# A change to a kernel

A Trainium2 kernel in raw Bass. Each change is traced through the code before it is run; then its result is given, and at the end why.

## The inputs

The reference program's inputs, by name, type and shape:

~~~text
x: float32 [4096, 128]
adj: float32 [4096, 4096]
L0_gnn_kernel: float32 [128, 128]
L0_gnn_bias: float32 [128]
L0_gnn_beta: float32 [4096]
L1_gnn_H_v: float32 [128, 1]
L2_gnn_W: float32 [128, 256]
L2_gnn_b: float32 [128]
L3_gnn_Wq: float32 [128, 128]
L3_gnn_bq: float32 [128]
L3_gnn_Wk: float32 [128, 128]
L3_gnn_bk: float32 [128]
L3_gnn_Wv: float32 [128, 128]
L3_gnn_bv: float32 [128]
L3_gnn_Ws: float32 [128, 128]
L3_gnn_bs: float32 [128]
L3_gnn_Wb: float32 [384, 1]
~~~

## The kernel

This version passes the check below. Parts that the changes do not touch are left out, as marked.

~~~python
from contextlib import ExitStack
import numpy as np
import concourse.bass as bass
from concourse import mybir
F32 = mybir.dt.float32
BF16 = mybir.dt.bfloat16
I32 = mybir.dt.int32
ALU = mybir.AluOpType
ACT = mybir.ActivationFunctionType
AX = mybir.AxisListType
P = 128
N = 4096
T = N // P
NB = 8
BW = N // NB
TB = BW // P
NQ = 4
MQ = T // NQ
SEEN = 2 * (NQ - 1)
H = 4
C = P // H
NC = N // P
QC = 4
QW = QC * P
HALF = QC // 2
NP = N // QW
QUADS = T * NP
NBUF = 3
STEPS = -(-QUADS // NBUF)
BEHIND = NBUF + 1
ZERO_ROW = NB * P * T * TB
FT = 8
EPS = 1e-5
NEG = -1e30
HIGH = 1e30
LOW = 0.1 * NEG
TINY = 1e-30
SCALE = float(np.float32(1.0) / np.float32(np.sqrt(C)))
def build(nc, x, adj_rows, k0, b0, beta, hv, w2, b2, wq, bq, wkvs, bkvs, wb, out, h1_table, h2_table, kv_table,
          adj_table, mask_table):
    ctx = ExitStack()
    with ctx:
        def sb(name, shape, dt=F32):
            return ctx.enter_context(nc.sbuf_tensor(name, shape, dt))
        def sem(name):
            return ctx.enter_context(nc.semaphore(name))
        x_sb = sb("x_sb", [P, T, P])
# ... lines 48 to 61 left out
        bq_sb = sb("bq_sb", [P, 1])
        wkvs_sb = sb("wkvs_sb", [P, 3 * P])
        bkvs_bc = sb("bkvs_bc", [P, 3 * P])
        wb_bc = sb("wb_bc", [P, 3 * P])
        hv_bc = sb("hv_bc", [P, P])
        h_t = sb("h_t", [P, 2, P + 1])
        hT = sb("hT", [P, 2, P])
        aggT = sb("aggT", [P, BW])
        totals = {k: sb(f"totals{k}", [P, T + 1, n]) for k, n in ((1, 1), (3, H))}
        tops = {k: sb(f"tops{k}", [P, T + 1, n]) for k, n in ((1, 1), (3, H))}
        rden = sb("rden", [P, FT, H])
        some = sb("some", [P, FT, H])
        zed = sb("zed", [P, FT, 1])
        unread = sb("unread", [P, MQ // 2 * TB, P], BF16)
        tiny = sb("tiny", [P, 1])
        half_neg = sb("half_neg", [P, 1])
        work = sb("work", [P, 31240])
        tri = sb("tri", [P, P], BF16)
        ones_b = sb("ones_b", [P, P], BF16)
        iota_s = sb("iota_s", [P, P, T], BF16)
        iota_c = sb("iota_c", [P, NC, T], BF16)
        iota_m = sb("iota_m", [P, T], BF16)
        iota_p = sb("iota_p", [P, 1])
        gate = sb("gate", [P, TB, T])
        iota_j = sb("iota_j", [P, TB, NP])
# ... lines 87 to 132 left out
        e1 = e[:, :, 0, :]
        eT = work[:, 12800:14848].rearrange("p (c h n) -> p c h n", c=QC, h=H)
        kT = work[:, 14848:15360]
        outT, hmean, sm = (work[:, 15360 + P * n:15360 + P * n + P] for n in range(3))
        qs = work[:, 16384:16768].rearrange("p (b n) -> p b n", b=NBUF)
        mk = work[:, 16768:17536].bitcast(BF16).rearrange("p (b n) -> p b n", b=NBUF)
        junk = work[:, 24704:24832]
        kvrow = work[:, 24832:25344].rearrange("p (b f) -> p b f", b=2)
        acc = work[:, 25344:29568].rearrange("p (t f) -> p t f", t=T + 1)
        fin = work[:, 6656:10752].rearrange("p (v t f) -> p v t f", v=4, t=FT)
        qT = work[:, 20480:24704]
        xr = h_sb
        ps = ctx.enter_context(nc.psum_tensor("ps", [P, 8, 512], F32))
        ld = sem("ld")
        iotas = sem("iotas")
        flag_ready = sem("flag_ready")
        slot_seen = sem("slot_seen")
        place_done = sem("place_done")
        place_read = sem("place_read")
        coded_ready = sem("coded_ready")
        list_done = sem("list_done")
        list_read = sem("list_read")
        link_i = sem("link_i")
        link_t = sem("link_t")
        link_l = sem("link_l")
# ... lines 158 to 172 left out
        link_e = {k: sem(f"link_e{k}") for k in (1, 2, 3)}
# ... lines 174 to 189 left out
        stat_done2 = sem("stat_done2")
        qs_ready = sem("qs_ready")
        mk_ready = sem("mk_ready")
        mk_free = sem("mk_free")
        mk_stored = [sem(f"mk_stored{b}") for b in range(NBUF)]
        mk_all = sem("mk_all")
        kT_done = sem("kT_done")
        kT_out = sem("kT_out")
        s_done = sem("s_done")
        s_read = sem("s_read")
        oT_out = sem("oT_out")
        o_done = sem("o_done")
        z_ready = sem("z_ready")
        ez_ready = sem("ez_ready")
        fin_out = sem("fin_out")
        cst = sem("cst")
        block = ctx.enter_context(nc.Block())
        stat_done = [sem(f"stat_done{k}") for k in range(2)]
        ln_ready = sem("ln_ready")
        var_ready = sem("var_ready")
        std_ready = sem("std_ready")
        ht_ready = [sem(f"ht_ready{k}") for k in range(4)]
        tr_done = {k: sem(f"tr_done{k}") for k in (0, 2, 3)}
        hT_ready = {k: sem(f"hT_ready{k}") for k in (0, 2, 3)}
        proj_done = {k: sem(f"proj_done{k}") for k in (0, 2, 3)}
        post_done = [sem(f"post_done{k}") for k in range(4)]
# ... lines 216 to 235 left out
        NLD = 16
        def wait(eng, s, value):
            if isinstance(value, int) and value <= 0:
                return
            eng.wait_ge(s, value)
        def settle(eng):
            eng.nop(nofuse=True)
        def each_tile(eng, body, n=T):
            body(0, 0)
            body(1, 1)
            with eng.Fori(1, n // 2) as i:
                body(2 * i, 0)
                body(2 * i + 1, 1)
        def overlapped(eng, head, tail, n=T):
            head(0, 0)
            head(1, 1)
            tail(0, 0)
            head(2, 0)
            tail(1, 1)
            with eng.Fori(1, n // 2 - 1) as i:
                head(2 * i + 1, 1)
                tail(2 * i, 0)
                head(2 * i + 2, 0)
                tail(2 * i + 1, 1)
            head(n - 1, 1)
            tail(n - 2, 0)
            tail(n - 1, 1)
        class Quad:
            def __init__(self, turn, b):
                self.turn, self.b, self.q = turn + b // NBUF, b % NBUF, NBUF * turn + b
            def ahead(self, n):
                turn = self.turn + (self.b + n) // NBUF if (self.b + n) // NBUF else self.turn
                return Quad(turn, (self.b + n) % NBUF)
        def each_quad(eng, body):
            last = eng.value_load(stepsi[0:1, 0:1], min_val=1, max_val=STEPS)
            with eng.Fori(0, last) as i:
                for b in range(NBUF):
                    body(Quad(i, b))
            return last
        def adj_loaded(eng, k, g):
            eng.wait_ge(ac_full[k][g.b], 16 * (g.turn + 1))
        def nodes_gathered(eng, k, g):
            eng.wait_ge(hg_full[k][g.b], 16 * QC * (g.turn + 1))
        def quad_value(eng, table, q, most):
            return eng.value_load(table[0:1, bass.ds(q, 1)], min_val=0, max_val=most)
        class Link:
            def __init__(self, dve, s, per, turn=0):
                self.dve, self.s, self.per, self.base, self.n = dve, s, per, per * turn, 0
            def __call__(self, ins):
                self.n += 1
                assert self.n <= self.per
                ins.then_inc(self.s, 1)
                self.dve.wait_ge(self.s, self.base + self.n)
                settle(self.dve)
            def end(self):
                assert self.n == self.per, self.n
        @block.sync
        def _(sp):
            sp.dma_start(x_sb[:, :, :], x.rearrange("(t p) f -> p t f", p=P)).then_inc(ld, 16)
            for dst, src in ((k0_sb[:, :], k0), (w2_sb[:, :, :], w2.rearrange("(a f) o -> f a o", a=2)),
                             (hv_bc[:, :], hv.rearrange("f a -> a f").to_broadcast([P, P])),
# ... lines 297 to 303 left out
            for j, (w, b) in enumerate(zip(wkvs, bkvs)):
                sp.dma_start(wkvs_sb[:, j * P:(j + 1) * P], w).then_inc(ld, 16)
                sp.dma_start(bkvs_bc[:, j * P:(j + 1) * P],
                             b.rearrange("(a f) -> a f", a=1).to_broadcast([P, P])).then_inc(ld, 16)
            def block_rows(nb, q):
                return adj_rows[bass.ds(nb * (P * T * TB), P * T * TB), :].rearrange(
                    "(p m t) n -> p m (t n)", p=P, m=T)[:, q * MQ:(q + 1) * MQ, :]
            for q in range(NQ):
                sp.dma_start(ring[:, q, :, :], block_rows(0, q)).then_inc(slot_full[q], 16)
            with sp.Fori(1, NB) as nb:
                for q in range(NQ):
                    sp.wait_ge(slot_used[q] if q < NQ - 1 else agg_done, nb)
                    sp.wait_ge(slot_summed[q], nb)
                    settle(sp)
# ... lines 318 to 325 left out
            def store_rows(k):
                table, row, ready = {1: (h1_table, h_t[:, :, :], post_done[1]),
                                     2: (h2_table, h_t[:, :, 0:P], ht_ready[2]),
                                     3: (kv_table, kvrow, post_done[3])}[k]
                with sp.Fori(0, T // 2) as i:
                    for b in range(2):
                        sp.wait_ge(ready, 2 * i + b + 1)
                        sp.dma_start(table[bass.ds((2 * i + b) * P, P), :], row[:, b, :]).then_inc(row_stored[k][b], 16)
            def adj_read(eng, k, q):
                if k == 3:
                    eng.wait_ge(s_read, H * q + 1)
                else:
                    s, n = {1: (lgT_ready, 1), 2: (pv_done[2], 2)}[k]
                    eng.wait_ge(s, q + n)
            def load_adj(k):
                def load(g):
                    q, b = g.q, g.b
                    if k == 3:
                        sp.dma_start(mk[:, b, :], mask_table[bass.ds(q * P, P), :]).then_inc(ac_full[k][b], 16)
                        return
                    sp.dma_start(ac[:, b, :, :], adj_table[bass.ds(q * P, P), :]
                                 .rearrange("p (c n) -> p c n", c=QC)).then_inc(ac_full[k][b], 16)
                def store_mask(g):
                    sp.wait_ge(mk_ready, g.q + 2)
                    settle(sp)
                    sp.dma_start(mask_table[bass.ds(g.q * P, P), :], mk[:, g.b, :]).then_inc(mk_stored[g.b], 16)
                def mask_stored(g):
                    sp.wait_ge(mk_stored[g.b], 16 * (g.turn + 1))
                    settle(sp)
                    sp.sem_inc(mk_free, 1)
                def step(g):
                    adj_read(sp, k, g.q)
                    load(g.ahead(NBUF - 1))
                    if k == 1:
                        store_mask(g)
                        mask_stored(g)
                for b in range(NBUF - 1):
                    load(Quad(0, b))
                steps = each_quad(sp, step)
                if k == 1:
                    end = Quad(steps, 0)
                    sp.wait_ge(mk_ready, end.q + 2)
                    for n in range(NBUF - 1):
                        sp.dma_start(mask_table[bass.ds((end.q + n) * P, P), :], mk[:, 0, :]).then_inc(mk_all, 16)
                    sp.wait_ge(mk_all, 16 * (NBUF - 1))
                    settle(sp)
                for b in range(NBUF - 1):
                    adj_loaded(sp, k, Quad(steps, b))
                    settle(sp)
            store_rows(1)
            sp.wait_ge(tables_ready, 1)
            sp.wait_ge(ag_all, 1)
            load_adj(1)
            store_rows(2)
            load_adj(2)
            store_rows(3)
            load_adj(3)
            with sp.Fori(0, 4) as i:
                sp.wait_ge(link_e[3], 15 * i + 15)
                sp.dma_start(out[bass.ds(i * (N // 4), N // 4), :].rearrange("(t p) f -> p t f", p=P),
                             x_sb[:, bass.ds(8 * i, 8), :]).then_inc(fin_out, 16)
            sp.wait_ge(fin_out, 64)
        @block.gpsimd
        def _(pool):
            for s in primed:
                pool.sem_inc(s, 1)
            nc.gpsimd.iota(iota_s[:, :, :], [[1, P], [0, T]], 0, 0, True).then_inc(iotas, 1)
            nc.gpsimd.iota(iota_c[:, :, :], [[1, NC], [0, T]], 0, 0, True).then_inc(iotas, 1)
            nc.gpsimd.iota(iota_m[:, :], [[1, T]], 0, 0, True).then_inc(iotas, 1)
            nc.gpsimd.iota(iota_p[:, :], [[1, 1]], 0, 1, True).then_inc(iotas, 1)
            nc.gpsimd.iota(iota_j[:, :, :], [[0, TB], [QW, NP]], 0, 0, True).then_inc(iotas, 1)
            nc.gpsimd.iota(row0[:, :], [[P * T * TB, NB], [1, TB]], -ZERO_ROW, 0, True).then_inc(iotas, 1)
            nc.gpsimd.iota(qnum[:, :], [[P, 3]], 0, 1, True).then_inc(iotas, 1)
            nc.gpsimd.iota(step_at[:, :], [[NBUF, STEPS]], 0, 0, True).then_inc(iotas, 1)
            nc.gpsimd.memset(ones_b[:, :], 1.0).then_inc(iotas, 1)
            nc.gpsimd.memset(tri[:, :], 1.0).then_inc(iotas, 1)
            nc.gpsimd.memset(gate[:, :, :], 1.0).then_inc(iotas, 1)
            pool.wait_ge(iotas, 11)
            nc.gpsimd.memset(gate[:, :, 0:1], 0.0).then_inc(iotas, 1)
            nc.gpsimd.affine_select(out=tri[:, :], in_=tri[:, :], compare_op=ALU.is_gt, fill=0.0,
                                    base=0, pattern=[[1, P]], channel_multiplier=-1).then_inc(iotas, 1)
            nc.gpsimd.memset(ident[:, :], 0.0).then_inc(cst, 1)
            nc.gpsimd.memset(ones[:, :], 1.0).then_inc(cst, 1)
            nc.gpsimd.memset(zeros[:, :], 0.0).then_inc(cst, 1)
            nc.gpsimd.memset(half_neg[:, :], 0.5 * NEG).then_inc(cst, 1)
            pool.wait_ge(cst, 4)
            nc.gpsimd.affine_select(out=ident[:, :], in_=ident[:, :], compare_op=ALU.not_equal, fill=1.0,
                                    base=0, pattern=[[-1, P]], channel_multiplier=1).then_inc(cst, 1)
            nc.gpsimd.memset(node_idx[:, T, :], N).then_inc(padded, 1)
            nc.gpsimd.memset(ag[:, :, :], 0.0).then_inc(padded, 1)
            pool.wait_ge(padded, 2)
            def store_half(q, half, rows):
                pool.dma_start(adj_table[bass.ds(q * P, P), half * HALF * P:(half + 1) * HALF * P]
                               .rearrange("p (c n) -> p c n", c=HALF), rows).then_inc(ag_stored[half], 16)
            for half in range(2):
                store_half(QUADS + BEHIND, half, ag[:, half * HALF:(half + 1) * HALF, :])
# ... lines 422 to 455 left out
            def gather_nodes(k):
                rows, table = {1: (hg1, h1_table), 2: (hg2, h2_table), 3: (kvg, kv_table)}[k]
                def gather(g):
                    q, b = g.q, g.b
                    column = quad_value(pool, quad_col, q, T * NC)
                    nc.gpsimd.tensor_copy(stage[:, b, :], node_idx[:, :, :].rearrange("p t c -> p (t c)")[:, bass.ds(column, QC)]
                                          ).then_inc(staged[k], 1)
                    pool.wait_ge(staged[k], q + 1)
                    settle(pool)
                    for c in range(QC):
                        nc.gpsimd.indirect_dma_start(
                            out=rows[:, b, c, :], out_offset=None, in_=table,
                            in_offset=bass.IndirectOffsetOnAxis(ap=stage[:, b, c:c + 1], axis=0)).then_inc(hg_full[k][b], 16)
                def step(g):
                    pool.wait_ge(pv_done[k], g.q + 2)
                    settle(pool)
                    gather(g.ahead(NBUF - 1))
                pool.wait_ge(tables_ready, 1)
                for b in range(2):
                    pool.wait_ge(row_stored[k][b], 16 * (T // 2))
                for b in range(NBUF - 1):
                    gather(Quad(0, b))
                steps = each_quad(pool, step)
                for b in range(NBUF - 1):
                    nodes_gathered(pool, k, Quad(steps, b))
                    settle(pool)
            pool.wait_ge(pads, 16 * 5)
            for k in (1, 2, 3):
                gather_nodes(k)
        @block.scalar
        def _(act):
            def normalise(k):
                act.wait_ge(var_ready, k + 1)
                nc.scalar.activation(lnw[:, 3, :], lnw[:, 2, :], ACT.Sqrt).then_inc(std_ready, 1)
                act.wait_ge(ln_ready, k + 1)
                def relu(t, b):
                    if k in (0, 2, 3):
                        wait(act, tr_done[k], t - 1)
                    if k == 0:
                        wait(act, ht_copied, t - 1)
                    if k == 1:
                        wait(act, mean_done, t - 1)
                    if k in (1, 2) and not isinstance(t, int):
                        act.wait_ge(row_stored[k][b], 8 * (t - b))
                    nc.scalar.activation(h_t[:, b, 0:P], x_sb[:, t, :], ACT.Relu, bias=nmean[:, bass.ds(t, 1)],
                                         scale=rstd[:, bass.ds(t, 1)]).then_inc(ht_ready[k], 1)
                each_tile(act, relu)
            def use_exp():
                nc.scalar.activation(tiny[:, 0:1], ones[:, 0:1], ACT.Exp)
# ... lines 505 to 523 left out
            def exps1(g):
                q, b = g.q, g.b
                act.wait_ge(mx_ready[1], q + 2)
                act.wait_ge(eT_done[1], q + 1)
                act.wait_ge(pv_read[1], q + 1)
                nc.scalar.activation(alpha[:, b:b + 1], grown[:, b:b + 1], ACT.Exp).then_inc(al_ready[1], 1)
                nc.scalar.activation(e1[:, b, :], ps[:, b, :], ACT.Exp, bias=nbest[:, b:b + 1],
                                     accum_out=part[:, b:b + 1]).then_inc(e_ready[1], 1)
            def mask1(g):
                act.wait_ge(mk_free, g.q + 1)
                nc.scalar.activation(mk[:, g.b, :], ps[:, g.b, :], ACT.Relu, bias=half_neg[:, 0:1],
                                     scale=-1.0).then_inc(mk_ready, 1)
            def turned1(g):
                act.wait_ge(eT_done[1], g.q + 2)
                act.wait_ge(pv_done[1], g.q + 2)
                nc.scalar.activation(eT[:, :, 0, :], ps[:, 3, :].rearrange("p (c n) -> p c n", c=QC),
                                     ACT.Copy).then_inc(eT_out[1], 1)
            def step1(g):
                turned1(g)
                exps1(g.ahead(1))
                mask1(g.ahead(1))
# ... lines 545 to 551 left out
            with act.Fori(0, NB) as nb:
                act.wait_ge(w_done, nb + 1)
                settle(act)
                nc.scalar.activation(aggT[:, :], acc[:, bass.ds(nb * TB, TB), :].rearrange("p t f -> p (t f)"),
                                     ACT.Copy).then_inc(agg_ready, 1)
            normalise(3)
            def keys(g):
                q, b = g.q, g.b
                act.wait_ge(kT_done, q + 2)
                act.wait_ge(s_done, H * q + 1)
                nc.scalar.activation(kT[:, :], ps[:, 0, :], ACT.Copy).then_inc(kT_out, 1)
            grown3, nbest3, alpha3, part3 = (sm[:, 12 * n + 12:12 * n + 24].rearrange("p (b h) -> p b h", b=NBUF)
                                             for n in range(1, 5))
            def exps3(g, heads):
                q, b = g.q, g.b
                if 0 in heads:
                    act.wait_ge(mx_ready[3], q + 2)
                    act.wait_ge(pv_read[3], q + 1)
                    nc.scalar.activation(alpha3[:, b, :], grown3[:, b, :], ACT.Exp, scale=SCALE).then_inc(al_ready[3], 1)
                for h in heads:
                    nc.scalar.activation(e[:, b, h, :], e[:, b, h, :], ACT.Exp, bias=nbest3[:, b, h:h + 1],
                                         scale=SCALE, accum_out=part3[:, b, h:h + 1]).then_inc(e_ready[3], 1)
            def step3(g):
                q = g.q
                for c in (0, 2):
                    act.wait_ge(eT_done[3], QC * q + c + 2)
                    act.wait_ge(pv_done[3], q + 2)
                    nc.scalar.activation(eT[:, c, :, :], ps[:, 5, :].rearrange("p (h n) -> p h n", h=H),
                                         ACT.Copy).then_inc(eT_out[3], 1)
                exps3(g.ahead(1), (0, 1))
                act.wait_ge(pv_done[3], q + 3)
                act.wait_ge(o_done, q + 1)
                nc.scalar.activation(outT[:, :], ps[:, 7, 0:P], ACT.Copy).then_inc(oT_out, 1)
                keys(g.ahead(2))
                exps3(g.ahead(1), (2, 3))
            use_exp()
            keys(Quad(0, 0))
            exps3(Quad(0, 0), range(H))
            keys(Quad(0, 1))
            each_quad(act, step3)
            with act.Fori(0, T // FT) as i:
                act.wait_ge(z_ready, i + 1)
                nc.scalar.activation(zed[:, :, :], zed[:, :, :], ACT.Exp, scale=-1.0).then_inc(ez_ready, 1)
        @block.vector
        def _(dve):
            dve.wait_ge(ld, 16 * NLD)
            dve.wait_ge(cst, 5)
            dve.wait_ge(iotas, 13)
            def row_stats(k, nb):
                for j in range(TB):
                    ins = nc.vector.bn_stats(stats[:, TB * nb + j, :], x_sb[:, TB * nb + j, :])
                ins.then_inc(stat_done[k], 1)
            def moments(k, count):
                if count is not None:
                    dve.wait_ge(stat_done[k], count)
# ... lines 607 to 622 left out
            def node_terms(k):
                def score(t, b):
                    dve.wait_ge(ht_ready[1], t + 1)
                    wait(dve, post_done[1], t)
                    nc.vector.tensor_tensor_reduce(out=junk, in0=h_t[:, b, 0:P], in1=hv_bc[:, :], scale=1.0,
                                                   scalar=0.0, op0=ALU.mult, op1=ALU.add,
                                                   accum_out=h_t[:, b, P:P + 1]).then_inc(post_done[1], 1)
                def features(t, b):
                    dve.wait_ge(ht_ready[k], t + 1)
                    if k == 0:
                        nc.vector.tensor_copy(h_sb[:, t, :], h_t[:, b, 0:P]).then_inc(ht_copied, 1)
                    dve.wait_ge(tr_done[k], t + 1)
                    wait(dve, proj_done[k], t - 1)
                    nc.vector.tensor_copy(hT[:, b, :], ps[:, b, 0:P]).then_inc(hT_ready[k], 1)
                def products(t, b):
# ... lines 638 to 643 left out
                    else:
# ... lines 645 to 648 left out
                        ins = nc.vector.tensor_scalar(qT[:, bass.ds(t * P, P)], ps[:, 4 + b, 0:P], bq_sb[:, 0:1],
                                                      None, ALU.add)
                    ins.then_inc(post_done[k], 1)
                if k == 1:
                    each_tile(dve, score)
                else:
                    overlapped(dve, features, products)
            def seen_of(nb):
                return seen[:, bass.ds(nb % 2, 1), :, :].rearrange("p a t m -> p (a t) m")
            def mark(nb):
                dve.wait_ge(slot_seen, SEEN * nb + SEEN + 1)
                dve.wait_ge(slot_summed[NQ - 1], nb + 1)
                nc.vector.tensor_scalar(flag[:, :, :], seen_of(nb)[:, :, :], 0.0, None, ALU.not_equal).then_inc(flag_ready, 1)
# ... lines 662 to 686 left out
            def code(nb, j):
# ... lines 688 to 692 left out
                nc.vector.tensor_tensor(coded[:, b, 2, :, :], iota_c[:, :, :], chunk[:, j:j + 1, :]
                                        .to_broadcast([P, NC, T]), ALU.is_equal).then_inc(link_t, 1)
                dve.wait_ge(link_t, n + 1)
                nc.vector.tensor_tensor(coded[:, b, 0, :, :], coded[:, b, 2, :, :], iota_m[:, :]
# ... lines 697 to 744 left out
            def reduce_slot(nb, q):
                dve.wait_ge(slot_full[q], 16 * nb + 16 if not isinstance(nb, int) else 16 * (nb + 1))
                if q == 0:
                    dve.wait_ge(deg_done, nb + 1)
                ins = nc.vector.tensor_reduce(degp[:, q, :], ring[:, q, :, :].rearrange("p m n -> p n m"), AX.X, ALU.add)
                if q == NQ - 1:
                    ins = nc.vector.tensor_reduce(seen_of(nb)[:, :, q * MQ:(q + 1) * MQ].rearrange("p t m -> p m t"),
                                        ring[:, q, :, :].rearrange("p m (t n) -> p m t n", t=TB), AX.X, ALU.max,
                                        apply_absolute_value=True)
                ins.then_inc(slot_summed[q], 1)
# ... lines 755 to 811 left out
            def clear(k):
                if k != 2:
                    nc.vector.memset(sm[:, 3:6] if k == 1 else sm[:, 12:24], 0.0)
                    nc.vector.memset(totals[k][:, :, :], 0.0)
                nc.vector.memset(acc, 0.0).then_inc(state_reset[k], 1)
                dve.wait_ge(state_reset[k], 2)
# ... lines 818 to 831 left out
            def maxima(g):
                q, b = g.q, g.b
                old = best[:, (b - 1) % NBUF:(b - 1) % NBUF + 1]
                capped = cap[:, bass.ds(q, 1)]
                dve.wait_ge(lg_done, q + 2)
                link = Link(dve, link_m[1], 2, q)
                link(nc.vector.tensor_reduce(want, ps[:, b, :], AX.X, ALU.max))
                link(nc.vector.scalar_tensor_tensor(best[:, b:b + 1], old, capped, want, ALU.min, ALU.max))
                link.end()
                nc.vector.scalar_tensor_tensor(grown[:, b:b + 1], old, capped, best[:, b:b + 1], ALU.min, ALU.subtract)
                nc.vector.tensor_scalar(nbest[:, b:b + 1], best[:, b:b + 1], -1.0, None, ALU.mult).then_inc(mx_ready[1], 1)
# ... lines 843 to 857 left out
            def wide(v, f=P):
                return v.to_broadcast([P, FT, f])
# ... lines 860 to 878 left out
            def step1(g):
                logits(g.ahead(1))
                maxima(g.ahead(1))
                add_up(g)
            dve.wait_ge(mean_done, T + 1)
            nc.vector.tensor_scalar(hmean, ps[:, 6, 0:P], 1.0 / N, None, ALU.mult).then_inc(post_done[1], 1)
            dve.wait_ge(post_done[1], T + 1)
            clear(1)
            logits(Quad(0, 0))
# ... lines 888 to 895 left out
            def step2(g):
                q, b = g.q, g.b
                t = quad_value(dve, quad_tile, q, T)
                dve.wait_ge(pv_done[2], q + 3)
                settle(dve)
                nc.vector.tensor_tensor(acc[:, t, :], acc[:, t, :], ps[:, b, 0:P], ALU.add).then_inc(pv_read[2], 1)
                dve.wait_ge(pv_read[2], q + 3)
                settle(dve)
# ... lines 904 to 925 left out
            def queries(g):
                q, b = g.q, g.b
                t = 0 if isinstance(q, int) and q == 0 else quad_value(dve, quad_tile, q, T)
                if not isinstance(q, int):
                    dve.wait_ge(s_done, H * q - 2 * H + 1)
                nc.vector.tensor_copy(qs[:, b, :], qT[:, bass.ds(t * P, P)]).then_inc(qs_ready, 1)
            def scores(g, heads):
                q, b = g.q, g.b
                if not isinstance(q, int):
                    dve.wait_ge(eT_done[3], QC * q - QC + 1)
                adj_loaded(dve, 3, g)
                for h in heads:
                    dve.wait_ge(s_done, H * q + h + 2)
                    settle(dve)
                    nc.vector.tensor_tensor_reduce(out=e[:, b, h, :], in0=ps[:, 1 + h, :], in1=mk[:, b, :], scale=1.0,
                                                   scalar=-3.0e38, op0=ALU.subtract, op1=ALU.max,
                                                   accum_out=want3[:, b, h:h + 1]).then_inc(s_read, 1)
            def maxima3(g):
                q, b = g.q, g.b
                old, capped = best3[:, (b - 1) % NBUF, :], cap[:, bass.ds(q, 1)]
                dve.wait_ge(s_read, H * q + H + 1)
                settle(dve)
                link = Link(dve, link_m[3], 1, q)
                link(nc.vector.scalar_tensor_tensor(best3[:, b, :], old, capped, want3[:, b, :], ALU.min, ALU.max))
                link.end()
                nc.vector.scalar_tensor_tensor(grown3[:, b, :], old, capped, best3[:, b, :], ALU.min, ALU.subtract)
                nc.vector.tensor_scalar(nbest3[:, b, :], best3[:, b, :], -SCALE, None, ALU.mult).then_inc(mx_ready[3], 1)
            def turned3(g, c):
                dve.wait_ge(eT_done[3], QC * g.q + c + 2)
                dve.wait_ge(pv_done[3], g.q + 2)
                nc.vector.tensor_copy(eT[:, c, :, :], ps[:, 6, :].rearrange("p (h n) -> p h n", h=H)).then_inc(eT_outd, 1)
            def add_up3(g):
                q, b = g.q, g.b
                t = quad_value(dve, quad_tile, q, T)
                total = totals[3][:, bass.ds(t, 1), :].rearrange("p t h -> p (t h)")
                link = Link(dve, link_u, 2, q)
                dve.wait_ge(al_ready[3], q + 2)
                dve.wait_ge(e_ready[3], H * q + H + 2)
                settle(dve)
                nc.vector.tensor_copy(tops[3][:, bass.ds(t, 1), :].rearrange("p t h -> p (t h)"), best3[:, b, :])
                heads = acc[:, t, :].rearrange("p (h c) -> p h c", h=H)
                nc.vector.tensor_tensor(heads, heads, per_head(alpha3[:, b, :]), ALU.mult)
                link(nc.vector.tensor_tensor(total, total, alpha3[:, b, :], ALU.mult))
                link(nc.vector.tensor_tensor(total, total, part3[:, b, :], ALU.add))
                link.end()
                dve.wait_ge(o_done, q + 2)
                settle(dve)
                nc.vector.tensor_tensor(acc[:, t, :], acc[:, t, :], ps[:, 7, P:2 * P], ALU.add).then_inc(pv_read[3], 1)
                dve.wait_ge(pv_read[3], q + 3)
                settle(dve)
            def finish3(i):
                link = Link(dve, link_e[3], 15, i)
                tiles = bass.ds(FT * i, FT)
                o, dif, prod, more_prod = (fin[:, n, :, :] for n in range(4))
                own = xr[:, tiles, :]
                wide_wb = [wb_bc[:, n * P:(n + 1) * P].rearrange("p (a f) -> p a f", a=1).to_broadcast([P, FT, P])
                           for n in range(3)]
                link(nc.vector.tensor_scalar(rden[:, :, :], totals[3][:, tiles, :], TINY, None, ALU.max))
                link(nc.vector.reciprocal(rden[:, :, :], rden[:, :, :]))
                link(nc.vector.tensor_scalar(some[:, :, :], tops[3][:, tiles, :], 0.5 * LOW, None, ALU.is_gt))
                link(nc.vector.tensor_tensor(rden[:, :, :], rden[:, :, :], some[:, :, :], ALU.mult))
                link(nc.vector.tensor_tensor(o.rearrange("p t (c h) -> p t h c", h=H),
                                             acc[:, tiles, :].rearrange("p t (h c) -> p t h c", h=H),
                                             rden[:, :, :].rearrange("p t (h a) -> p t h a", a=1)
                                             .to_broadcast([P, FT, H, C]), ALU.mult))
                link(nc.vector.tensor_tensor(dif, o, own, ALU.subtract))
                nc.vector.tensor_tensor(prod, o, wide_wb[0], ALU.mult)
                link(nc.vector.tensor_tensor(more_prod, own, wide_wb[1], ALU.mult))
                link(nc.vector.tensor_tensor(prod, prod, more_prod, ALU.add))
                link(nc.vector.tensor_tensor(more_prod, dif, wide_wb[2], ALU.mult))
                link(nc.vector.tensor_tensor(prod, prod, more_prod, ALU.add))
                nc.vector.tensor_reduce(zed[:, :, 0:1].rearrange("p t a -> p (t a)"), prod, AX.X, ALU.add).then_inc(z_ready, 1)
                dve.wait_ge(ez_ready, i + 1)
                settle(dve)
                link(nc.vector.tensor_scalar(zed[:, :, :], zed[:, :, :], -1.0, -1.0, ALU.mult, ALU.add))
                link(nc.vector.reciprocal(zed[:, :, :], zed[:, :, :]))
                link(nc.vector.tensor_tensor(dif, dif, wide(zed[:, :, :]), ALU.mult))
                link(nc.vector.tensor_tensor(o, o, dif, ALU.add))
                link(nc.vector.tensor_tensor(x_sb[:, tiles, :], o, x_sb[:, tiles, :], ALU.add))
                link.end()
            def step3(g):
                scores(g.ahead(1), (0, 1))
                turned3(g, 1)
                scores(g.ahead(1), (2, 3))
                maxima3(g.ahead(1))
                turned3(g, 3)
                queries(g.ahead(2))
                add_up3(g)
            clear(3)
            nc.vector.memset(qT[:, T * P:(T + 1) * P], 0.0)
            queries(Quad(0, 0))
            scores(Quad(0, 0), range(H))
            maxima3(Quad(0, 0))
            queries(Quad(0, 1))
            end = Quad(each_quad(dve, step3), 0)
            dve.wait_ge(e_ready[3], H * end.q + H + 2)
            settle(dve)
            with dve.Fori(0, T // FT) as i:
                finish3(i)
        @block.tensor
        def _(pe):
            mm = nc.tensor.matmul
            pe.wait_ge(cst, 5)
            pe.wait_ge(iotas, 13)
            pe.wait_ge(ld, 16 * NLD)
            def project(k):
                def add_rows(t, b):
                    pe.wait_ge(ht_ready[1], t + 1)
                    mm(ps[:, 6, 0:P], ones[:, :], h_t[:, b, 0:P], start=isinstance(t, int) and t == 0,
                       stop=False).then_inc(mean_done, 1)
                def turn(t, b):
                    pe.wait_ge(ht_ready[k], t + 1)
                    wait(pe, hT_ready[k], t - 1)
                    nc.tensor.transpose(ps[:, b, 0:P], h_t[:, b, 0:P], ident[:, :]).then_inc(tr_done[k], 1)
                def multiply(t, b):
                    pe.wait_ge(hT_ready[k], t + 1)
                    wait(pe, post_done[k], t - 1)
                    got = ps[:, 2 + b, 0:P]
                    if k == 0:
                        ins = mm(got, hT[:, b, :], k0_sb[:, :], start=True, stop=True)
                    elif k == 2:
                        ins = mm(got, hT[:, b, :], w2_sb[:, 0, :], start=True, stop=True)
                    else:
                        mm(ps[:, 2 + b, 0:3 * P], hT[:, b, :], wkvs_sb[:, :], start=True, stop=True)
                        ins = mm(ps[:, 4 + b, 0:P], wq_sb[:, :], hT[:, b, :], start=True, stop=True)
                    ins.then_inc(proj_done[k], 1)
# ... lines 1052 to 1055 left out
            def places(nb):
                pe.wait_ge(flag_ready, nb + 3)
                pe.wait_ge(place_read, nb + 1)
                flags = flag[:, :, :].rearrange("p t m -> p (t m)")
                mm(ps[:, 5, 128:256], tri[:, :], flags, start=True, stop=True)
                mm(ps[:, 5, 256:384], ones_b[:, :], flags, start=True, stop=True).then_inc(place_done, 1)
            def a_list(nb, j):
                n = nb * TB + j
                pe.wait_ge(coded_ready, n + 1)
                pe.wait_ge(list_read, n + 1)
                for m in range(T):
                    ins = mm(ps[:, 7 if j % 2 else 3, 0:3 * NC], onehot[:, j % 2, :, m],
                             coded[:, j % 2, :, :, m].rearrange("p v c -> p (v c)"), start=(m == 0), stop=(m == T - 1))
                ins.then_inc(list_done, 1)
            def block0(nb, last):
# ... lines 1071 to 1073 left out
                for q in range(NQ):
                    pe.wait_ge(slot_full[q], 16 * (nb + 1))
                    for m in range(MQ):
                        ins = mm(ps[:, 0, :], h_sb[:, q * MQ + m, :], ring[:, q, m, :],
                                 start=(q + m == 0), stop=(q * MQ + m == T - 1))
                    ins.then_inc(slot_used[q] if q < NQ - 1 else agg_done, 1)
                    if last is not None and q < NQ - 1:
                        a_list(last, q)
# ... lines 1082 to 1096 left out
            pe.wait_ge(ht_copied, T)
            pe.wait_ge(post_done[0], T)
            block0(0, None)
            with pe.Fori(1, NB) as nb:
# ... lines 1101 to 1113 left out
            def logits(g):
                q, b = g.q, g.b
                pe.wait_ge(lgT_ready, q + 2)
                pe.wait_ge(mk_ready, q + 1)
                for c in range(QC):
                    ins = nc.tensor.transpose(ps[:, b, c * P:(c + 1) * P], lgT[:, b, c, :], ident[:, :])
                ins.then_inc(lg_done, 1)
# ... lines 1121 to 1138 left out
            def neighbours(g):
                q, b = g.q, g.b
                adj_loaded(pe, 2, g)
                nodes_gathered(pe, 2, g)
                pe.wait_ge(pv_read[2], q + 1)
                for c in range(QC):
                    ins = mm(ps[:, b, 0:P], hg2[:, b, c, :], ac[:, b, c, :], start=(c == 0), stop=(c == QC - 1))
                ins.then_inc(pv_done[2], 1)
            def step2(g):
                neighbours(g.ahead(1))
# ... lines 1149 to 1158 left out
            def turn_rows(g):
                q, b = g.q, g.b
                nodes_gathered(pe, 3, g)
                pe.wait_ge(kT_out, q + 1)
                for c in range(QC):
                    ins = nc.tensor.transpose(ps[:, 0, c * P:(c + 1) * P], kvg[:, b, c, 0:P], ident[:, :])
                ins.then_inc(kT_done, 1)
            def scores(g):
                q, b = g.q, g.b
                pe.wait_ge(kT_out, q + 2)
                pe.wait_ge(qs_ready, q + 2)
                pe.wait_ge(s_read, H * q + 1)
                for h in range(H):
                    rows = slice(C * h, C * h + C)
                    mm(ps[:, 1 + h, :], qs[rows, b, :], kT[rows, :], start=True, stop=True).then_inc(s_done, 1)
            def turn_exps(g, chunks):
                q, b = g.q, g.b
                pe.wait_ge(e_ready[3], H * q + H + 2)
                for c in chunks:
                    pe.wait_ge(eT_outd if c % 2 else eT_out[3], 2 * q + c // 2 + 1)
                    for h in range(H):
                        ins = nc.tensor.transpose(ps[:, 5 + c % 2, h * P:(h + 1) * P], e[:, b, h, c * P:(c + 1) * P],
                                                  ident[:, :])
                    ins.then_inc(eT_done[3], 1)
            def values(g):
                q, b = g.q, g.b
                pe.wait_ge(pv_read[3], q + 2)
                for c in range(QC):
                    pe.wait_ge(eT_outd if c % 2 else eT_out[3], 2 * q + c // 2 + 2)
                    for h in range(H):
                        ins = mm(ps[C * h:C * h + C, 7, 0:P], kvg[:, b, c, P + C * h:P + C * h + C], eT[:, c, h, :],
                                 start=(c == 0), stop=(c == QC - 1))
                ins.then_inc(pv_done[3], 1)
            def step3(g):
                scores(g.ahead(1))
                turn_exps(g, range(QC))
                values(g)
                turn_rows(g.ahead(2))
                pe.wait_ge(oT_out, g.q + 2)
                nc.tensor.transpose(ps[:, 7, P:2 * P], outT[:, :], ident[:, :]).then_inc(o_done, 1)
# ... lines 1199 to 1202 left out
def kernel(**inputs):
# ... lines 1204 to 1217 left out
    a = {n: nc.dram_tensor("in_" + n, v.shape, mybir.dt.from_np(v.dtype), kind="ExternalInput").ap()
         for n, v in arrays.items()}
    out = nc.dram_tensor("out_x", (N, P), F32, kind="ExternalOutput").ap()
    h1_table, h2_table, kv_table, adj_table = (
        nc.dram_tensor(n, shape, F32, kind="Internal").ap()
        for n, shape in (("h1_table", (N + 1, P + 1)), ("h2_table", (N + 1, P)), ("kv_table", (N + 1, 2 * P)),
                         ("adj_table", ((QUADS + BEHIND + 1) * P, QW))))
    mask_table = nc.dram_tensor("mask_table", ((QUADS + BEHIND + 1) * P, QW), BF16, kind="Internal").ap()
# ... lines 1226 to 1230 left out
~~~

## The check

Each version is built for the chip and then run in the instruction-level simulator with its race detector on. The run must end, and the outputs must be finite and agree with the reference within bounds. A version can fail by a data race, a semaphore race, a deadlock, NaN or inf, wrong values, a read of memory that it has not written, or a refusal by the build. The simulator fills memory that was never written with NaN and refuses most reads of bytes that still belong to an earlier tile.

## Change 1, to the kernel above

~~~diff
--- before.py
+++ after.py
@@ -30,6 +30,8 @@
 BEHIND = NBUF + 1
 ZERO_ROW = NB * P * T * TB
 FT = 8
+GROUPS = T // FT
+FIN_LINKS = 4 + 7 * GROUPS
 EPS = 1e-5
 NEG = -1e30
 HIGH = 1e30
@@ -71,7 +73,6 @@
         tops = {k: sb(f"tops{k}", [P, T + 1, n]) for k, n in ((1, 1), (3, H))}
         rden = sb("rden", [P, FT, H])
         some = sb("some", [P, FT, H])
-        zed = sb("zed", [P, FT, 1])
         unread = sb("unread", [P, MQ // 2 * TB, P], BF16)
         tiny = sb("tiny", [P, 1])
         half_neg = sb("half_neg", [P, 1])
@@ -142,6 +143,10 @@
         fin = work[:, 6656:10752].rearrange("p (v t f) -> p v t f", v=4, t=FT)
         qT = work[:, 20480:24704]
         xr = h_sb
+        rden3, some3 = (work[:, 29568 + H * T * n:29568 + H * T * (n + 1)].rearrange("p (t h) -> p t h", h=H) for n in range(2))
+        zed3, xz = (work[:, 29824 + T * n:29824 + T * (n + 1)] for n in range(2))
+        xw = work[:, 18432:20480].rearrange("p (b t f) -> p b t f", b=2, t=FT)
+        prodw = work[:, 5120:6144].rearrange("p (t f) -> p t f", t=FT)
         ps = ctx.enter_context(nc.psum_tensor("ps", [P, 8, 512], F32))
         ld = sem("ld")
         iotas = sem("iotas")
@@ -199,6 +204,11 @@
         s_read = sem("s_read")
         oT_out = sem("oT_out")
         o_done = sem("o_done")
+        wb_ready = sem("wb_ready")
+        xw_ready = sem("xw_ready")
+        xz_ready = sem("xz_ready")
+        xs_ready = sem("xs_ready")
+        dif_ready = sem("dif_ready")
         z_ready = sem("z_ready")
         ez_ready = sem("ez_ready")
         fin_out = sem("fin_out")
@@ -260,6 +270,12 @@
             head(n - 1, 1)
             tail(n - 2, 0)
             tail(n - 1, 1)
+        def wide_row(v):
+            return v.rearrange("p (a f) -> p a f", a=1).to_broadcast([P, FT, P])
+        def turned_out(i):
+            return 5 if i == 0 else 1 + 7 * i
+        def blended(i):
+            return 14 + 7 * i if i < GROUPS - 1 else FIN_LINKS
         class Quad:
             def __init__(self, turn, b):
                 self.turn, self.b, self.q = turn + b // NBUF, b % NBUF, NBUF * turn + b
@@ -380,11 +396,11 @@
             load_adj(2)
             store_rows(3)
             load_adj(3)
-            with sp.Fori(0, 4) as i:
-                sp.wait_ge(link_e[3], 15 * i + 15)
-                sp.dma_start(out[bass.ds(i * (N // 4), N // 4), :].rearrange("(t p) f -> p t f", p=P),
-                             x_sb[:, bass.ds(8 * i, 8), :]).then_inc(fin_out, 16)
-            sp.wait_ge(fin_out, 64)
+            for i in range(GROUPS):
+                sp.wait_ge(link_e[3], blended(i))
+                sp.dma_start(out[FT * P * i:FT * P * (i + 1), :].rearrange("(t p) f -> p t f", p=P),
+                             x_sb[:, FT * i:FT * i + FT, :]).then_inc(fin_out, 16)
+            sp.wait_ge(fin_out, 16 * GROUPS)
         @block.gpsimd
         def _(pool):
             for s in primed:
@@ -482,6 +498,20 @@
             pool.wait_ge(pads, 16 * 5)
             for k in (1, 2, 3):
                 gather_nodes(k)
+            pool.wait_ge(wb_ready, 1)
+            pool.wait_ge(post_done[3], T)
+            for i in range(GROUPS):
+                rows = xr[:, FT * i:FT * i + FT, :]
+                wait(pool, xz_ready, i - 1)
+                nc.gpsimd.tensor_tensor(xw[:, i % 2, :, :], rows, wide_row(wb_bc[:, P:2 * P]), ALU.mult).then_inc(xw_ready, 1)
+            for i in range(GROUPS):
+                rows = slice(FT * i, FT * i + FT)
+                nc.gpsimd.tensor_tensor(x_sb[:, rows, :], x_sb[:, rows, :], xr[:, rows, :], ALU.add).then_inc(xs_ready, 1)
+            pool.wait_ge(xs_ready, GROUPS)
+            for i in range(GROUPS):
+                rows = slice(FT * i, FT * i + FT)
+                pool.wait_ge(link_e[3], turned_out(i))
+                nc.gpsimd.tensor_tensor(xr[:, rows, :], fin[:, i, :, :], xr[:, rows, :], ALU.subtract).then_inc(dif_ready, 1)
         @block.scalar
         def _(act):
             def normalise(k):
@@ -589,9 +619,21 @@
             exps3(Quad(0, 0), range(H))
             keys(Quad(0, 1))
             each_quad(act, step3)
-            with act.Fori(0, T // FT) as i:
+            def row_sums(i):
+                act.wait_ge(xw_ready, i + 1)
+                for j in range(FT):
+                    ins = nc.scalar.activation(xw[:, i % 2, j, :], xw[:, i % 2, j, :], ACT.Copy,
+                                               accum_out=xz[:, FT * i + j:FT * i + j + 1])
+                ins.then_inc(xz_ready, 1)
+            def exps_of(i):
+                zeds = zed3[:, FT * i:FT * i + FT]
                 act.wait_ge(z_ready, i + 1)
-                nc.scalar.activation(zed[:, :, :], zed[:, :, :], ACT.Exp, scale=-1.0).then_inc(ez_ready, 1)
+                nc.scalar.activation(zeds, zeds, ACT.Exp).then_inc(ez_ready, 1)
+            row_sums(0)
+            for i in range(1, GROUPS):
+                row_sums(i)
+                exps_of(i - 1)
+            exps_of(GROUPS - 1)
         @block.vector
         def _(dve):
             dve.wait_ge(ld, 16 * NLD)
@@ -973,35 +1015,40 @@
                 nc.vector.tensor_tensor(acc[:, t, :], acc[:, t, :], ps[:, 7, P:2 * P], ALU.add).then_inc(pv_read[3], 1)
                 dve.wait_ge(pv_read[3], q + 3)
                 settle(dve)
-            def finish3(i):
-                link = Link(dve, link_e[3], 15, i)
-                tiles = bass.ds(FT * i, FT)
-                o, dif, prod, more_prod = (fin[:, n, :, :] for n in range(4))
-                own = xr[:, tiles, :]
-                wide_wb = [wb_bc[:, n * P:(n + 1) * P].rearrange("p (a f) -> p a f", a=1).to_broadcast([P, FT, P])
-                           for n in range(3)]
-                link(nc.vector.tensor_scalar(rden[:, :, :], totals[3][:, tiles, :], TINY, None, ALU.max))
-                link(nc.vector.reciprocal(rden[:, :, :], rden[:, :, :]))
-                link(nc.vector.tensor_scalar(some[:, :, :], tops[3][:, tiles, :], 0.5 * LOW, None, ALU.is_gt))
-                link(nc.vector.tensor_tensor(rden[:, :, :], rden[:, :, :], some[:, :, :], ALU.mult))
-                link(nc.vector.tensor_tensor(o.rearrange("p t (c h) -> p t h c", h=H),
-                                             acc[:, tiles, :].rearrange("p t (h c) -> p t h c", h=H),
-                                             rden[:, :, :].rearrange("p t (h a) -> p t h a", a=1)
-                                             .to_broadcast([P, FT, H, C]), ALU.mult))
-                link(nc.vector.tensor_tensor(dif, o, own, ALU.subtract))
-                nc.vector.tensor_tensor(prod, o, wide_wb[0], ALU.mult)
-                link(nc.vector.tensor_tensor(more_prod, own, wide_wb[1], ALU.mult))
-                link(nc.vector.tensor_tensor(prod, prod, more_prod, ALU.add))
-                link(nc.vector.tensor_tensor(more_prod, dif, wide_wb[2], ALU.mult))
-                link(nc.vector.tensor_tensor(prod, prod, more_prod, ALU.add))
-                nc.vector.tensor_reduce(zed[:, :, 0:1].rearrange("p t a -> p (t a)"), prod, AX.X, ALU.add).then_inc(z_ready, 1)
-                dve.wait_ge(ez_ready, i + 1)
-                settle(dve)
-                link(nc.vector.tensor_scalar(zed[:, :, :], zed[:, :, :], -1.0, -1.0, ALU.mult, ALU.add))
-                link(nc.vector.reciprocal(zed[:, :, :], zed[:, :, :]))
-                link(nc.vector.tensor_tensor(dif, dif, wide(zed[:, :, :]), ALU.mult))
-                link(nc.vector.tensor_tensor(o, o, dif, ALU.add))
-                link(nc.vector.tensor_tensor(x_sb[:, tiles, :], o, x_sb[:, tiles, :], ALU.add))
+            def finish3():
+                link = Link(dve, link_e[3], FIN_LINKS)
+                def out_of(i):
+                    return fin[:, i, :, :]
+                def zeds(i):
+                    return zed3[:, FT * i:FT * i + FT]
+                def outputs(i):
+                    tiles = slice(FT * i, FT * i + FT)
+                    link(nc.vector.tensor_tensor(out_of(i).rearrange("p t (c h) -> p t h c", h=H),
+                                                 acc[:, tiles, :].rearrange("p t (h c) -> p t h c", h=H),
+                                                 rden3[:, tiles, :].rearrange("p t (h a) -> p t h a", a=1)
+                                                 .to_broadcast([P, FT, H, C]), ALU.mult))
+                    link(nc.vector.tensor_tensor(prodw, out_of(i), wide_row(wb_bc[:, 0:P]), ALU.mult))
+                    link(nc.vector.tensor_reduce(zeds(i), prodw, AX.X, ALU.add))
+                    dve.wait_ge(xz_ready, i + 1)
+                    nc.vector.tensor_tensor(zeds(i), zeds(i), xz[:, FT * i:FT * i + FT], ALU.add).then_inc(z_ready, 1)
+                def blend(i):
+                    tiles = slice(FT * i, FT * i + FT)
+                    dve.wait_ge(ez_ready, i + 1)
+                    link(nc.vector.tensor_scalar(zeds(i), zeds(i), 1.0, None, ALU.add))
+                    link(nc.vector.reciprocal(zeds(i), zeds(i)))
+                    dve.wait_ge(dif_ready, i + 1)
+                    link(nc.vector.tensor_tensor(out_of(i), xr[:, tiles, :], zeds(i).rearrange("p (t a) -> p t a", a=1)
+                                                 .to_broadcast([P, FT, P]), ALU.mult))
+                    link(nc.vector.tensor_tensor(x_sb[:, tiles, :], out_of(i), x_sb[:, tiles, :], ALU.add))
+                link(nc.vector.tensor_scalar(rden3, totals[3][:, 0:T, :], TINY, None, ALU.max))
+                link(nc.vector.reciprocal(rden3, rden3))
+                link(nc.vector.tensor_scalar(some3, tops[3][:, 0:T, :], 0.5 * LOW, None, ALU.is_gt))
+                link(nc.vector.tensor_tensor(rden3, rden3, some3, ALU.mult))
+                outputs(0)
+                for i in range(1, GROUPS):
+                    outputs(i)
+                    blend(i - 1)
+                blend(GROUPS - 1)
                 link.end()
             def step3(g):
                 scores(g.ahead(1), (0, 1))
@@ -1011,6 +1058,9 @@
                 turned3(g, 3)
                 queries(g.ahead(2))
                 add_up3(g)
+            nc.vector.tensor_tensor(wb_bc[:, 0:P], wb_bc[:, 0:P], wb_bc[:, 2 * P:3 * P], ALU.add)
+            nc.vector.tensor_tensor(wb_bc[:, P:2 * P], wb_bc[:, P:2 * P], wb_bc[:, 2 * P:3 * P],
+                                    ALU.subtract).then_inc(wb_ready, 1)
             clear(3)
             nc.vector.memset(qT[:, T * P:(T + 1) * P], 0.0)
             queries(Quad(0, 0))
@@ -1020,8 +1070,7 @@
             end = Quad(each_quad(dve, step3), 0)
             dve.wait_ge(e_ready[3], H * end.q + H + 2)
             settle(dve)
-            with dve.Fori(0, T // FT) as i:
-                finish3(i)
+            finish3()
         @block.tensor
         def _(pe):
             mm = nc.tensor.matmul
~~~

### Trace

**1. Diff in order.**
- Constants: `GROUPS` = 32/8 = 4, `FIN_LINKS` = 4 + 28 = 32.
- `zed` is dropped. New views of `work`: `rden3` 29568:29696, `some3` 29696:29824, `zed3` 29824:29856, `xz` 29856:29888, `xw` 18432:20480, `prodw` 5120:6144.
- Five new semaphores: `wb_ready`, `xw_ready`, `xz_ready`, `xs_ready`, `dif_ready`.
- Helpers `wide_row`, `turned_out`, `blended`.
- SP: the output loop is unrolled and waits on `link_e[3]` at `blended(i)`.
- Pool: three new loops write `xw`, `x_sb` and `xr` (which is `h_sb`).
- ACT: `row_sums` and `exps_of` replace the Exp loop.
- DVE: `finish3` is rewritten, and two instructions change `wb_bc` before `clear(3)`.

**2. Algebra.** Old: the score is o·w0 + own·w1 + (o−own)·w2, then `zed` becomes −1/(1+e^−s), and the result is o − σ(s)(o−own). New: `wb_bc[0:P]` becomes w0+w2 and `wb_bc[P:2P]` becomes w1−w2, so o·(w0+w2) + own·(w1−w2) is the same score. `exps_of` drops `scale=-1.0`, `blend` adds 1.0 and takes the reciprocal, giving 1/(1+e^s) = 1−σ. The output is `x_sb` + own + (1−σ)(o−own), which equals the old one. As s grows, 1/(1+e^s) goes to 0, the correct limit. The second `wb_bc` instruction reads slices P:2P and 2P:3P only, so it does not depend on the first.

**3. Link numbers.** The four `rden3`/`some3` links are 1–4. `outputs(0)` takes 5, 6, 7; its final add carries `z_ready`, not a link. `outputs(1)` takes 8–10, `blend(0)` 11–14, `outputs(2)` 15–17, `blend(1)` 18–21, `outputs(3)` 22–24, `blend(2)` 25–28, `blend(3)` 29–32. `turned_out` gives 5, 8, 15, 22: in each case the link of the write to `out_of(i)`. `blended` gives 14, 21, 28, 32: in each case the `x_sb` write. `link.end()` sees n = 32. Only DVE increments `link_e[3]`, so the counts cannot be met by another source.

**4. Can the four queues stop each other?** Pool issues `xw` 0 and 1 with no slot wait, since `wait` skips −1 and 0. Trip 2 waits `xz_ready` 1 and trip 3 waits 2.
ACT's order is `row_sums(0)`, `row_sums(1)`, `exps_of(0)`, `row_sums(2)`, `exps_of(1)`, `row_sums(3)`, `exps_of(2)`, `exps_of(3)`.
- `row_sums(0)` and `row_sums(1)` need `xw_ready` 1 and 2, both free, so `xz_ready` reaches 2 and releases all of Pool's first loop.
- `exps_of(0)` needs `z_ready` 1, which DVE reaches from `outputs(0)` once `xz_ready` is 1.
- DVE's `blend(0)` needs `ez_ready` 1 and `dif_ready` 1; Pool reaches the latter after its `xs` loop and link 5, already past.
- Middle trip: `exps_of(1)` needs `z_ready` 2 from `outputs(1)`, which precedes `blend(0)` on DVE and needs only `xz_ready` 2.
- Last: `exps_of(3)` needs `outputs(3)`, which follows `blend(1)`; that needs `ez_ready` 2 and `dif_ready` 2 (link 8). All precede it.
The chain runs forward and no cycle forms.

**5. Is the early Pool work reading finished data?** Pool waits `post_done[3]` at T. `store_rows(3)` waits the same semaphore at t+1 and `multiply` at t−1, so it starts at zero and 32 means all 32 products. The printed `qT` write carries that increment; the writer of `h_sb` for layer 3 lies in left-out lines of `products`, so this cannot be read off directly. The old `finish3` read the same `xr` much later, on DVE. If the write precedes `ins` in the products loop, DVE's strict FIFO, which the Trainium skill states under PSUM's engine-versus-sequencer instructions, puts it before the increment. `wb_ready` comes from the second `wb_bc` instruction on the same queue, with `ld` waited earlier.

**6. Does Pool's change of `x_sb` meet a reader?** ACT's layer-3 `relu` reads `x_sb` and increments `ht_ready[3]`; `features` waits on it, and `post_done[3]` follows. The `bn_stats` reads precede normalisation. So every such read is before Pool's add. DVE's later use is in `blend`, after `dif_ready` i+1; Pool increments that after `pool.wait_ge(xs_ready, GROUPS)`, so the sum is complete first.

**7. Overwriting `xr` in place.** Pool's subtraction reads `fin[:, i]` and writes `xr`. Its earlier readers are Pool's own `xw` and `xs` instructions. Could one Q7 core run ahead of another? The Trainium skill's GPSIMD page warns that consecutive Pool instructions are no barrier across cores, but each core here touches its own 16 partitions, and the `xs_ready` wait stands between anyway. `fin[:, i]` is read after its link; `blend` overwrites it only after `dif_ready` i+1. DVE's `prodw` product reads `fin` alongside Pool, read against read.

**8. Slots of `xw`, and `xz`.** Trip 2 reuses slot 0 after `xz_ready` 1, carried by the eighth ACT instruction of `row_sums(0)`; trip 3 reuses slot 1 after 2. Each Copy works in place on one 128-wide row and writes one accumulator column; eight columns per group fill `xz` 0:32 exactly. DVE reads group i after `xz_ready` i+1. `part` is used the same way with `accum_out`, as a fresh sum per instruction.

**9. DVE chains.** `rden3` max, reciprocal, `some3` and product are each linked. Inside `outputs`, the `fin` write, product and reduce are each linked, so the next `prodw` write follows the previous read. `zeds(i)` goes through `z_ready` to ACT and returns by `ez_ready`. The two later `blend` reads of `zeds` follow links. No same-engine read follows its producer unwaited.

**10. Bytes shared with phase 3.** `fin` keeps 6656:10752, and DVE first writes it after the same `e_ready[3]` wait at `end.q`. That wait also covers PE's last `turn_rows`: ACT runs `keys(g.ahead(2))` before the last `exps3` heads, and `keys` waits `kT_done`. The whole tail of node gathers is thereby consumed before `prodw` is written. `xw` is written while phase 3 still runs: 18432:20480 starts after `mk` (ends 17536) and ends where `qT` starts, clear of `eT`, `kT`, `outT`, `sm`, `qs`, `kvrow` and `acc`. Layer-2 leftovers are behind `row_stored[3]`, which SP issues after `load_adj(2)`. The small views start where `acc` ends, and 29888 is below 31240. Views defined in lines 87 to 132 are left out; whether one is live in these ranges is not shown.

**11. Legality and removed names.** Pool operands are all SBUF, satisfying its ban on PSUM. Broadcast shapes match: [P, 8, 128] in every three-dimensional operand and [P, 8, 4, 32] in the head product. `totals[3][:, 0:T, :]` matches `rden3` [P, 32, 4]. No printed use of `zed` remains, and SBUF does not grow. SP's final wait is 64, four stores of 16.

**12. Weighing.** No printed line yields a fault; link counts, slot reuse and formula agree. The riskiest new access is Pool's early write of `xw` beside running phase 3, closed by the printed map between `mk` and `qT`, with left-out views as the remaining doubt. Next is Pool's `xr` read, closed by `pool.wait_ge(post_done[3], T)`. The forecast is that the version passes.

Verdict before the run: it passes the check (chance of passing: 80 in 100).

### Result

The version passed the check. It also gave the right result on a Trainium2 chip.

## Why change 1 passed

A near version failed with a data race:

~~~text
RaceCondition: Single-core race (core 0)
WRITE(work) without proper synchronization with prior op READ(work) which is PE instruction #4504, but this WRITE is only synchronized with PE instructions through #4503.
Prior Instruction I-5759 :  PE Matmult wait:S[oT_out]>=R[PE_tmp_5606] out=[dt.float32@ps_set+3712:[[4096, 128], [1, 128]]] in=[dt.float32@ident_set:[[128, 128], [1, 128]], dt.float32@work_set+15360:[[31240, 128], [1, 128]]] start_tensor_calc=True stop_tensor_calc=True is_transpose=True tile_size=(128, 128) tile_position=(0, 0)  update:S[o_done]++1
[cut]
~~~

From that version to this one:

~~~diff
--- before.py
+++ after.py
@@ -623,5 +623,5 @@
                 act.wait_ge(xw_ready, i + 1)
                 for j in range(FT):
-                    ins = nc.scalar.activation(outT[:, :], xw[:, i % 2, j, :], ACT.Copy,
+                    ins = nc.scalar.activation(xw[:, i % 2, j, :], xw[:, i % 2, j, :], ACT.Copy,
                                                accum_out=xz[:, FT * i + j:FT * i + j + 1])
                 ins.then_inc(xz_ready, 1)
~~~

`row_sums` needs only `accum_out`; its elementwise output is scrap, and where that scrap lands is all that the two versions differ in. This version writes it back with `nc.scalar.activation(xw[:, i % 2, j, :], xw[:, i % 2, j, :], ACT.Copy,`. That row belongs to 18432:20480. Pool filled it before `act.wait_ge(xw_ready, i + 1)` passed, and Pool refills the slot only after `xz_ready`. No printed PE instruction names `xw`; where left-out views such as `kvg` and `e` lie is not shown, and the passing run reports no race there.

The near version wrote `outT[:, :]`, which starts at 15360. The message's prior read is the transpose waiting on `oT_out` and incrementing `o_done`, input `work_set+15360`, output 3712 = 7·512 + 128, so it is `nc.tensor.transpose(ps[:, 7, P:2 * P], outT[:, :], ident[:, :])`. Inside `step3`, ACT waits `act.wait_ge(o_done, q + 1)` before each `outT` copy, which covers the previous quad's transpose. Between `each_quad(act, step3)` and the first `row_sums` nothing printed makes ACT wait for the last one: `xw_ready` comes from Pool, whose printed lines do not wait on `o_done`. The message cuts off the writer, but the `row_sums` Copy is the only line that differs between the failing and the passing version, so the write is that Copy. "only synchronized with PE instructions through #4503" fits the printed order: in PE's `step3` the `outT` transpose comes directly after `turn_rows(g.ahead(2))`, whose `kT_done` ACT waits for in `keys`.

The deciding rule is in the code and message: a write into `outT` needs the last `o_done`.

The trace in hindsight. The forecast was right. Steps 8 and 10 decided it: the Copy is in place, and `xw` is clear of `outT`. The trace never asked what ACT could still collide with once its quad loop ended, so the unwaited last `o_done` went unnamed. Recounted: links 4 + 4·7 = 32, waits 5, 8, 15, 22 and 14, 21, 28, 32, and `xz_ready` waits 1 and 2 all hold. Step 5 rested on the left-out lines of `products`, step 10 on the views in left-out lines. The passing run settles both for the simulator, and the right result on a chip agrees.

To carry over. When an instruction added after a pipelined loop needs a scrap output, check that the buffer's last reader on another engine has been waited for: a wait inside the loop may cover only the previous trip's reader.
